# A change to a kernel

A Trainium2 kernel in raw Bass. Each change is traced through the code before it is run; then its result is given, and at the end why.

## The kernel

This version passes the check below. Parts that the changes do not touch are left out, as marked.

~~~python
from contextlib import ExitStack
import concourse.bass as bass
from concourse import mybir
F32 = mybir.dt.float32
F32R = mybir.dt.float32r
BF16 = mybir.dt.bfloat16
I32 = mybir.dt.int32
U32 = mybir.dt.uint32
U8 = mybir.dt.uint8
ALU = mybir.AluOpType
ACT = mybir.ActivationFunctionType
AX = mybir.AxisListType
ds = bass.ds
P = 128
D = 128
Q = 1024
QT = Q // P
HALF = Q // 2
HEADS = 16
DH = D // HEADS
KEYS = 6404
PAIR = 640
NBLK = PAIR // P
NP = -(-KEYS // PAIR)
# ... lines 25 to 27 left out
MIN_PAIRS = 2
PROD = 4 * DH
STACK = (slice(0, 64), slice(64, P))
PRODUCTS = (1, 64 + 3)
MAXROWS = slice(0, 100, 33)
PENROWS = (34, 65)
DIRECT = 2
# ... lines 35 to 41 stand in the diff
HALFT = KPAD // 2
E = 8
# ... lines 44 to 47 left out
VW = DH + 1
def decoder_layer(nc, t, out):
    ctx = ExitStack()
    with ctx:
        def sb(name, shape, dt=F32):
            return ctx.enter_context(nc.sbuf_tensor(name, shape, dt))
# ... lines 54 to 57 left out
        def dram(name, shape, dt=F32):
            return nc.dram_tensor(name, shape, dt, kind="Internal").ap()
        x = sb("x", [P, QT, D])
        xT = sb("xT", [P, Q])
        wq_s, wo_s = sb("wq_s", [P, D]), sb("wo_s", [P, D])
        wq_x, wk_x, wv_x, wo_x = (sb(n, [P, D]) for n in ("wq_x", "wk_x", "wv_x", "wo_x"))
# ... lines 64 to 70 stand in the diff
        qcon = sb("qcon", [P, DIRECT])
# ... lines 72 to 78 stand in the diff
        ident = sb("ident", [P, P])
        sel = sb("sel", [P, 8, HEADS, DH])
        penI = sb("penI", [P, P], BF16)
        ones = sb("ones", [P, P], BF16)
        onesf = sb("onesf", [P, P])
        orow = sb("orow", [1, P])
        zerof = sb("zerof", [P, (HEADS - DIRECT) * HALF * 4 // P])
        zrow = sb("zrow", [P, 256], BF16)
        wrow = sb("wrow", [P, 512], BF16)
# ... lines 88 to 90 left out
        Qs = sb("Qs", [P, HEADS, HALF], F32R)
# ... lines 92 to 101 left out
        mxc = sb("mxc", [P, 2, 2 * NP, QT])
# ... lines 103 to 113 left out
        steer = sb("steer", [1, 4], I32)
        sc1 = sb("sc1", [P, 8])
# ... lines 116 to 119 left out
        lg = sb("lg", [P, 6, QT, E])
# ... lines 121 to 140 left out
        qlow = {a: r[:, Q:2 * Q] for a, r in (("s", vroom), ("x", xroom))}
        qhigh = {a: r[:, 2 * Q:3 * Q].bitcast(F32R) for a, r in (("s", vroom), ("x", xroom))}
# ... lines 143 to 145 left out
        kz, khi = vroom[:, 5 * Q:6 * Q], vroom[:, 6 * Q:7 * Q].bitcast(F32R)
        aT, coefT = prob[:, 0, :], prob[0:E, 1, :]
# ... lines 148 to 165 stand in the diff
        for a_ in "sx":
            for n_ in ("q0_ready q0_hi q0_z q0_stack q_ready q_full q_high q_low q_out q_in0 q_in row_ready row_free "
                       "mx mx_split mx_turned mx_copied max_in0 max_in1 col_ready exp pv o_copied "
                       "o_in0 o_in1 o_back rden spread aT y res stats var std x xT xT_copied").split():
                sems[f"{a_}_{n_}"] = sem(f"{a_}_{n_}")
        def S(name):
            return sems[name]
        block = ctx.enter_context(nc.Block())
        def half_rows(repeated, f):
# ... lines 175 to 182 stand in the diff
        def wait_count(eng, semaphore, value):
# ... lines 184 to 193 left out
        def _(sp):
            def load(dst, src, name):
                sp.dma_start(dst, src).then_inc(S(name), 16)
            def row(name):
                return t[name].rearrange("(o f) -> o f", o=1)
            for h in range(2):
                load(xT[:, h * HALF:(h + 1) * HALF], t["xT"][:, h * HALF:(h + 1) * HALF], "in_xT")
# ... lines 201 to 206 stand in the diff
            load(Qs[34:35, DIRECT:HEADS, :].bitcast(F32).rearrange("o h q -> o (h q)"), onesf[:, 0:later], "pen_rows")
            load(Qs[64:66, DIRECT:HEADS, :].bitcast(F32).rearrange("o h q -> o (h q)"), onesf[:, 0:2 * later], "pen_rows")
# ... lines 209 to 218 stand in the diff
                load(Qs[MAXROWS, h, :].bitcast(F32).rearrange("o (t f) -> o t f", f=P), mxr[:, h % 2, :],
# ... lines 220 to 229 left out
            def o_back(a):
                for par in range(2):
                    sp.wait_ge(S(f"{a}_o_in{par}"), 16 * (HEADS // 2 - 1))
                h = HEADS - 2
# ... lines 234 to 253 stand in the diff
                if h == 2:
                    load(down[:, :], row("countdown").to_broadcast([P, NP]), "in_w")
# ... lines 256 to 258 left out
                if h == 3:
                    load(bv_x[:, :], t["bv_x"].rearrange("(p o) -> p o", o=1), "in_w")
                    load(wo_x[:, :], t["wo_x"], "in_w")
                    load(wr[:, :], t["wr"], "in_w")
                    load(br[:, :], row("br").to_broadcast([P, E]), "in_w")
# ... lines 264 to 271 stand in the diff
            p0 = sp.snap(sp.value_load(steer[0:1, 0:1], min_val=0, max_val=NP - MIN_PAIRS))
            n = sp.snap(sp.value_load(steer[0:1, 1:2], min_val=MIN_PAIRS, max_val=NP))
            n1 = sp.snap(sp.value_load(steer[0:1, 3:4], min_val=MIN_PAIRS - 1, max_val=NP - 1))
            load(ctxn[:, 1, :], t["ctxT"][:, ds(sp.snap(nc.s_assert_within(p0, 0, NP - 1)) * PAIR, PAIR)], "ctx_in1")
            sp.wait_ge(S("pen_made"), 1)
            load(pd.rearrange("o (a b) -> (o a) b", b=P), penr[:, :], "pen_out")
            def k_out(c, key):
# ... lines 279 to 307 left out
            sp.sem_inc(S("kl_in"), 48)
            sp.wait_ge(S("kl_clean"), 1)
            load(Qs[MAXROWS, DIRECT:HEADS, :].bitcast(F32).rearrange("o h q -> o (h q)"), zerof[:, :], "x_max_zero")
            with sp.Fori(0, n) as i:
                load_k(i, pair(i), 0)
# ... lines 313 to 323 stand in the diff
                        if h + 2 < HEADS:
# ... lines 325 to 339 left out
        def _(pool):
            g_ = nc.gpsimd
            pool.sem_inc(S("kl_free"), RS)
# ... lines 343 to 354 left out
            g_.memset(ones[:, :], 1.0).then_inc(S("cst"), 1)
            g_.memset(zrow[:, :], 0.0).then_inc(S("cst"), 1)
            g_.memset(eps[:, :], EPS).then_inc(S("cst"), 1)
            def low_q(a):
                for h in range(2):
                    w = slice(h * HALF, (h + 1) * HALF)
                    pool.wait_ge(S(a + "_q_full"), h + 1)
# ... lines 362 to 371 stand in the diff
                    pool.wait_ge(S("mask_used"), m - 1)
                pool.dma_start(maskI[m % 2], t["mask"][q * P:(q + 1) * P, w * HALFT:(w + 1) * HALFT]) \
                    .then_inc(S(f"mask_in{m % 2}"), 16)
            low_q("s")
# ... lines 376 to 382 stand in the diff
                pool.wait_ge(S(f"mask_in{m % 2}"), 16 * (m // 2 + 1))
# ... lines 384 to 398 left out
            pool.wait_ge(S("parts_known"), 1)
            g_.tensor_copy(big[:, 0:KL_W].bitcast(F32), rowk[:, 2:3].to_broadcast([P, KL_W])).then_inc(S("kl_clean"), 1)
            g_.tensor_copy(sel[:, :, :, :], ident[:, :].rearrange("p (h j) -> p j h", j=8).unsqueeze(3)
                           .to_broadcast([P, 8, HEADS, DH])).then_inc(S("sel_made"), 1)
            pool.wait_ge(S("s_q_out"), 32)
            g_.tensor_copy(Vx[:, :, :, DH:VW], real[:, :].unsqueeze(2).unsqueeze(3).to_broadcast([P, NB, HEADS, 1])) \
                .then_inc(S("vx_ones"), 1)
            g_.memset(mxc[:, :, :, :], LOWEST).then_inc(S("mx_init"), 1)
            pool.wait_ge(S("steered"), 1)
            n = pool.snap(pool.value_load(steer[0:1, 1:2], min_val=MIN_PAIRS, max_val=NP))
# ... lines 409 to 415 stand in the diff
                    pool.wait_ge(S("x_mx_turned"), h)
                parts = finx[:, :].rearrange("p (f t) -> p f t", f=2)
                g_.tensor_copy(mxh[:, :, 0, :], parts).then_inc(S("x_mx_part"), 1)
                pool.wait_ge(S("x_mx_part"), h + 1)
# ... lines 420 to 439 left out
                pool.sem_inc(S("kl_free"), 1)
# ... lines 441 to 454 left out
            def stream(gen):
# ... lines 456 to 472 left out
                def rows_alone(U, i):
                    rows_main(U)
                    if gen:
# ... lines 476 to 488 stand in the diff
                split_max(0)
                for g in range(HEADS):
                    T0 = pool.snap(n * g)
                    with pool.Fori(0, n1) as i:
                        T = pool.snap(T0 + i)
                        step(g, T, i, pool.snap(T + n + 1) if g + 1 < HEADS else None, pool.snap(i + 1), pool.snap(i + 1), None)
                    step(g, pool.snap(T0 + n1), n1, pool.snap(T0 + 2 * n) if g + 2 < HEADS else None, 0,
# ... lines 496 to 504 stand in the diff
                stream(False)
        @block.vector
        def _(dve):
# ... lines 508 to 513 left out
                dve.wait_ge(S("dve_chain"), marked[0])
# ... lines 515 to 520 stand in the diff
            dve.wait_ge(S("in_w0"), 16 * 4)
# ... lines 522 to 543 left out
            dve.sem_inc(S("parts_known"), 1)
# ... lines 545 to 556 left out
            dve.sem_inc(S("bias_moved"), 1)
# ... lines 558 to 612 left out
            def steering():
# ... lines 614 to 630 left out
                ch(v.tensor_tensor(sc1[:, 6:7], sc1[:, 6:7], sc1[:, 2:3], ALU.max))
                ch(v.tensor_scalar(sc1[:, 6:7], sc1[:, 6:7], float(MIN_PAIRS), None, ALU.max))
                ch(v.tensor_scalar(sc1[:, 7:8], sc1[:, 6:7], -1.0, float(NP), ALU.mult, ALU.add))
                ch(v.tensor_copy(steer[0:1, 0:1], sc1[0:1, 7:8]))
                ch(v.tensor_copy(steer[0:1, 1:2], sc1[0:1, 6:7]))
                ch(v.tensor_scalar(steer[0:1, 3:4], sc1[0:1, 6:7], -1.0, None, ALU.add))
                v.tensor_copy(steer[0:1, 2:3], sc1[0:1, 5:6]).then_inc(S("steered"), 1)
                ch(v.tensor_scalar(sc1[:, 0:1], sc1[:, 5:6], -PENALTY, PENALTY, ALU.mult, ALU.add))
                v.tensor_scalar(penr[:, :], M[0:NB, 192:192 + P], 0.0, sc1[0:NB, 0:1], ALU.is_equal, ALU.mult) \
                    .then_inc(S("pen_made"), 1)
                repeat_first("x", wq_x)
                v.tensor_scalar(bq["x"][:, :], bq["x"][:, :], SCALE, None, ALU.mult).then_inc(S("w0_ready"), 1)
            steering()
            dve.wait_ge(S("steered"), 1)
            n = dve.snap(dve.value_load(steer[0:1, 1:2], min_val=MIN_PAIRS, max_val=NP))
            n1 = dve.snap(dve.value_load(steer[0:1, 3:4], min_val=MIN_PAIRS - 1, max_val=NP - 1))
            p0 = dve.snap(dve.value_load(steer[0:1, 0:1], min_val=0, max_val=NP - MIN_PAIRS))
            def keys_of_pair(c, i):
                dve.wait_ge(S("x_k_ready"), i + 1)
                if c and not isinstance(i, int):
                    dve.wait_ge(S("kd_out"), i * 64)
                v.tensor_scalar(kx_f[c][:, :], RT[1][:, 0:PAIR], bk_x[:, 0:1], None, ALU.add).then_inc(S("x_k_f"), 1)
                v.tensor_scalar(kx_hi[c][:, :], RT[1][:, 0:PAIR], bk_x[:, 0:1], None, ALU.add).then_inc(S("x_k_hi"), 1)
# ... lines 654 to 660 left out
            v.tensor_copy(Vx[:, NB - NBLK:NB - 1, :, 0:DH], RT[0][:, 512:1024].rearrange("p (b h d) -> p b h d", b=NBLK - 1, d=DH))
# ... lines 662 to 670 stand in the diff
            def half_of(h):
                return slice(4 * h, 4 * h + 4), slice(h * HALF, (h + 1) * HALF)
# ... lines 673 to 704 left out
            dve.sem_inc(S("bias_moved"), 1)
# ... lines 706 to 708 left out
            dve.wait_ge(S("mx_init"), 1)
            dve.sem_inc(S("x_row_free"), 2)
            def row_max(h, i, U):
                parity = h % 2
                for u in range(RU):
                    dve.wait_ge(S("x_row_ready"), U * RU + (u + 1 + RU))
                    if u < 4:
# ... lines 716 to 724 stand in the diff
                with dve.Fori(0, n) as i:
                    row_max(h, i, dve.snap(U0 + i))
                dve.wait_ge(S("x_row_free"), dve.snap(n * (RU * (h + 1)) + 2))
                if h:
# ... lines 729 to 735 stand in the diff
                return a.unsqueeze(2).to_broadcast([P, QT, E])
# ... lines 737 to 745 left out
            dve.wait_ge(S("router_exp"), 1)
# ... lines 747 to 757 stand in the diff
                for e in range(E // 2):
                    for r in range(2):
# ... lines 760 to 762 left out
                        col = 4 * ((u // 2) % 2) + e
                        v.scalar_tensor_tensor(
                            out=x[:, q, :], in0=RT[(u // 2) % 2][:, r * 512 + e * D:r * 512 + (e + 1) * D],
                            scalar=lg[:, 5, q, col:col + 1], in1=x[:, q, :],
# ... lines 767 to 772 stand in the diff
                normalised("f", h, outs, "out_done")
        @block.scalar
        def _(act):
            def std(a, h):
                act.wait_ge(S(a + "_var"), 4 * h + 4)
                act.wait_ge(S("cst"), 8)
# ... lines 779 to 785 left out
            def first_query(a, h):
                act.wait_ge(S(a + "_q0_ready"), h + 1)
                src = (ST[0], O)[h]
# ... lines 789 to 801 left out
            def max_copy(a, h, bank):
                act.wait_ge(S(a + "_mx_turned"), h + 1)
                if h >= 2:
                    act.wait_ge(S(f"{a}_max_in{h % 2}"), 16 * (h // 2))
                nc.scalar.copy(mxr[:, h % 2, :], ST[bank][0:16, 0:P]).then_inc(S(a + "_mx_copied"), 1)
            def copy_o(a, g, pv):
                act.wait_ge(S(a + "_pv"), pv)
                if g >= 2:
                    act.wait_ge(S(f"{a}_o_in{g % 2}"), 16 * (g // 2))
                nc.scalar.copy(osb[:, g % 2, :], O[:, 0:256]).then_inc(S(a + "_o_copied"), 1)
# ... lines 812 to 826 left out
            for h in range(2):
                w = slice(h * HALF, (h + 1) * HALF)
                act.wait_ge(S("s_k_ready"), h + 1)
                nc.scalar.activation(khi[:, w], ST[1 + h][:, :], ACT.Identity, bias=krep[:, 0:1]).then_inc(S("s_k_hi"), 1)
            first_query("s", 1)
            act.wait_ge(S("bq_scaled"), 1)
            queries("s", 0)
# ... lines 834 to 852 stand in the diff
            n = act.snap(act.value_load(steer[0:1, 1:2], min_val=MIN_PAIRS, max_val=NP))
            n1 = act.snap(act.value_load(steer[0:1, 3:4], min_val=MIN_PAIRS - 1, max_val=NP - 1))
            p0 = act.snap(act.value_load(steer[0:1, 0:1], min_val=0, max_val=NP - MIN_PAIRS))
            act.wait_ge(S("vx_ones"), 1)
            with act.Fori(0, n1) as i:
                act.wait_ge(S("x_v_ready"), act.snap(i + 2))
# ... lines 859 to 874 left out
            def step_exp(T, k):
                act.wait_ge(S("x_col_ready"), T * NCOL + (k + 1 + NCOL))
                b = k // 2
                if k % 2 == 0:
                    act.wait_ge(S("x_pv"), T * NBLK + (b + 1))
                nc.scalar.activation(prob[:, b, (k % 2) * HALF:(k % 2 + 1) * HALF], ST[BANK[k]][:, :], ACT.Exp) \
                    .then_inc(S("x_exp"), 1)
# ... lines 882 to 890 stand in the diff
                        step_exp(T, k)
                    step_exp(T_next, 0)
                    step_exp(T_next, 1)
# ... lines 894 to 900 stand in the diff
# ... lines 901 to 908 left out
            for h in range(2):
                nc.scalar.copy(coefT[:, h * HALF:(h + 1) * HALF], ST[1 + h][0:E, :]).then_inc(S("coefT_copied"), 1)
# ... lines 911 to 914 left out
        def _(pe):
            mmul = nc.tensor.matmul
# ... lines 917 to 922 stand in the diff
                    if a == "s":
                        mmul(O[r, 0:1], half_rows(bkr[:, :, :], f), orow[:, 0:1], start=True, stop=True)
                    for h in range(DIRECT):
                        mm = mmul(O[r, 1 + h:2 + h], half_rows(bq0[a][:, h, :, :], f), orow[:, 0:1],
                                  start=True, stop=True)
                mm.then_inc(S("bias_ready"), 1)
            def project_q0(a, h):
                o = (ST[0], O)[h]
                for f in range(2):
                    mm = mmul(o[64 * f:64 * f + 64, :], half_rows(wq0[a][:, h, :, :], f),
                              xT[:, f * HALF:(f + 1) * HALF], start=True, stop=True)
                mm.then_inc(S(a + "_q0_ready"), 1)
# ... lines 935 to 940 stand in the diff
            pe.wait_ge(S("in_xT"), 32)
            project_q0("s", 0)
            for h in range(2):
                for f in range(2):
                    mm = mmul(ST[1 + h][64 * f:64 * f + 64, :], half_rows(wkr[:, :, :], f),
                              xT[:, h * HALF:(h + 1) * HALF], start=True, stop=True)
                mm.then_inc(S("s_k_ready"), 1)
            pe.wait_ge(S("bias_moved"), 1)
            project_q0("s", 1)
            def project_values_s(b0, b1):
# ... lines 951 to 953 left out
                for b in range(b0, b1):
                    mm = mmul(ST[2][:, b * DH:(b + 1) * DH], xT[:, b * P:(b + 1) * P], wv_s[:, :], start=True, stop=True)
                if b1 == QT:
                    mm.then_inc(S("s_v_ready"), 1)
            def turn_max(a, h, bank):
                pe.wait_ge(S(a + "_mx_split"), h + 1)
                nc.tensor.transpose(ST[bank][0:16, 0:P],
                                    mxh[:, :, :, :].bitcast(F32).rearrange("p f k t -> p (f k t)"), ident[:, :]) \
                    .then_inc(S(a + "_mx_turned"), 1)
            def have_max(a, g):
                pe.wait_ge(S(f"{a}_max_in{g % 2}"), 16 * (g // 2 + 1))
            def have_queries(a, h):
                if h < DIRECT:
                    pe.wait_ge(S(a + "_q0_stack"), h + 1)
                if h == DIRECT:
# ... lines 969 to 977 stand in the diff
                mmul(O[:, 0:256], zrow[:, 0:P], zrow[:, :], start=True, stop=False, skip_group_check=True)
            def add_values(v, slot):
                for q in range(4):
                    mm = mmul(O[32 * q:32 * q + VW, 0:256], v, prob[:, slot, q * 256:(q + 1) * 256],
# ... lines 982 to 1009 left out
            def self_values(c):
                g, b = c // SELF_U, c % SELF_U
                if c == 0:
                    pe.wait_ge(S("vs_made"), 1)
                if b == 0:
                    clear_o("s", g)
                pe.wait_ge(S("s_exp"), 2 * c + 2)
                add_values(Vs[:, b, :], c % SLOTS).then_inc(S("s_pv"), 1)
# ... lines 1018 to 1033 left out
            for r in range(SELF_U + LA):
# ... lines 1035 to 1044 left out
                if r == 1:
# ... lines 1046 to 1051 stand in the diff
                self_col(c, 0)
                if r < HEADS * SELF_U:
                    self_row(r, 1)
# ... lines 1055 to 1067 stand in the diff
                    sum_flags()
                if c == 123:
                    pe.wait_ge(S("in_w"), 16 * 13)
                    pe.wait_ge(S("ctx_in0"), 16)
                    pair_keys(0)
                    pair_values(RT[1][:, PAIR:PAIR + D], 0, NBLK - 1).then_inc(S("x_k_ready"), 1)
                if c == 124:
# ... lines 1075 to 1090 stand in the diff
                pe.wait_ge(S("x_k_f"), i + 1)
# ... lines 1092 to 1094 left out
                for b in range(NBLK):
                    mm = pair_values(ST[b // 4][:, (b % 4) * D:(b % 4 + 1) * D], 1, b)
                mm.then_inc(S("x_v_ready"), 1)
            def project_out(a, w):
                pe.wait_ge(S("sel_made"), 1)
                pe.wait_ge(S(a + "_rden"), 1)
                for j in range(8):
                    mm = mmul(RT[0][:, j * P:(j + 1) * P], sel[:, j, :, :].rearrange("p h d -> p (h d)"), rden[:, :],
# ... lines 1103 to 1112 stand in the diff
                    pe.wait_ge(S(a + "_x"), 4 * h + 4)
                    for q in range(4 * h, 4 * h + 4):
                        mm = nc.tensor.transpose(RT[0][:, q * P:(q + 1) * P], x[:, q, :], ident[:, :])
                    mm.then_inc(S(a + "_xT"), 1)
# ... lines 1117 to 1120 left out
            pe.wait_ge(S("w0_ready"), 2)
# ... lines 1122 to 1126 left out
                project_q0("x", h)
# ... lines 1128 to 1156 stand in the diff
                        pe.wait_ge(S("kcb"), T + 1)
                        if gen:
                            pe.wait_ge(S("gcol_ready"), T * 2 + 2)
                    if k == 4:
                        pe.wait_ge(S("kca"), T + 1)
                    if done is not None:
                        pe.wait_ge(S("x_exp"), done)
                    o = ST[BANK[k]]
                    mm = mmul(o[:, :], Kc[STACK[f], b, :], Qs[STACK[f], g, :],
                              start=True, stop=not gen, skip_group_check=True)
                    if gen:
                        for q in range(4):
                            mm = mmul(o[:, q * P:(q + 1) * P], gcol[:, 4 * f + q, b * P:(b + 1) * P], penI[:, :],
                                      start=False, stop=(q == 3), skip_group_check=True)
                    mm.then_inc(S("x_col_ready"), 1)
                    if gen and k == NCOL - 1:
                        pe.drain().then_inc(S("gcol_free"), 1)
                def values(g, T, b, done):
                    if b in (0, 3):
                        pe.wait_ge(S("vsb" if b else "vsa"), T + 1)
                    if done is not None:
                        pe.wait_ge(S("x_exp"), done)
                    add_values(vst[:, b, :], b).then_inc(S("x_pv"), 1)
# ... lines 1180 to 1201 stand in the diff
                    if g != g_before:
# ... lines 1203 to 1223 stand in the diff
                have_queries("x", 1)
# ... lines 1225 to 1227 left out
                for g in range(HEADS):
                    T0 = pe.snap(n * g)
# ... lines 1230 to 1299 left out
~~~

## The check

Each version is built for the chip and then run in the instruction-level simulator with its race detector on. The run must end, and the outputs must be finite and agree with the reference within bounds. A version can fail by a data race, a semaphore race, a deadlock, NaN or inf, wrong values, a read of memory that it has not written, or a refusal by the build. The simulator fills memory that was never written with NaN and refuses most reads of bytes that still belong to an earlier tile.

## Change 1, to the kernel above

~~~diff
--- before.py
+++ after.py
@@ -35,7 +35,8 @@
 RU = 6
 RS = NP + 2
 NCOL = 2 * NBLK
-BANK = (0, 1, 2, 0, 1, 2, 0, 1, 2, 1)
+BANK = (2, 0, 1, 2, 0, 1, 0, 2, 0, 1)
+AGAIN = tuple(min(d for d in range(1, NCOL) if BANK[k - d] == BANK[k]) for k in range(NCOL))
 SELF_U = 8
 LA = 7
 SLOTS = 5
@@ -64,7 +65,7 @@
         wk_s, wv_s = sb("wk_s", [P, DH]), sb("wv_s", [P, DH])
         bqrow = {a: sb(f"bqrow_{a}", [1, D]) for a in "sx"}
         bkrow = sb("bkrow", [1, DH])
-        bv_x, bvr = sb("bv_x", [P, 1]), sb("bvr", [P, P])
+        bv_x = sb("bv_x", [P, 1])
         krep = sb("krep", [P, 1])
         qrep = {a: sb(f"qrep_{a}", [P, DIRECT]) for a in "sx"}
         kcon = sb("kcon", [P, 1])
@@ -72,7 +73,7 @@
         bq = {a: sb(f"bq_{a}", [P, 1]) for a in "sx"}
         bk_x = sb("bk_x", [P, 1])
         bv_s = sb("bv_s", [P, DH])
-        bo = sb("bo", [P, D])
+        bo = {a: sb(f"bo_{a}", [1, D]) for a in "sx"}
         wkr, bkr = sb("wkr", [P, 9, DH]), sb("bkr", [1, 9, DH])
         wq0 = {a: sb(f"wq0_{a}", [P, DIRECT, 9, DH]) for a in "sx"}
         bq0 = {a: sb(f"bq0_{a}", [1, DIRECT, 9, DH]) for a in "sx"}
@@ -148,18 +149,18 @@
         kx_f, kx_lo = [kx_fa, prob[:, 3, 0:PAIR]], [kx_la, prob[:, 4, 0:PAIR]]
         kx_hi = [kx_ha, xroom[:, 0:PAIR].bitcast(F32R)]
         outs = prob[:, 2, :].rearrange("p (t d) -> p t d", d=D)
-        qd = {a: dram(f"qd_{a}", [2, D, Q]) for a in "sx"}
+        qd = {a: dram(f"qd_{a}", [2, DH, HEADS, Q]) for a in "sx"}
         kd, pd = dram("kd", [HEADS, PROD, KPAD]), dram("pd", [1, KPAD])
         od = {a: dram(f"od_{a}", [HEADS, 4, 32, 256]) for a in "sx"}
         RT = [ps(f"RT{n}", [P, Q]) for n in range(2)]
         ST = [ps(f"ST{n}", [P, 512]) for n in range(3)]
         O = ps("O", [P, 512])
         sems = {n_: sem(n_) for n_ in (
-            "in_xT in_w0 in_r in_w in_bo bo_added cst0 cst q_clean pen_rows bias_ready bias_moved parts_known "
-            "w0_ready sel_made bq_scaled s_k_ready s_k_hi s_k_z s_k_stack s_v_ready vs_ones vs_made "
+            "in_xT in_w0 in_r in_w in_bo cst0 cst q_clean pen_rows bias_ready bias_moved parts_known "
+            "w0_ready warm sel_made bq_scaled s_k_ready s_k_hi s_k_z s_k_stack s_v_ready vs_ones vs_made "
             "mask_in0 mask_in1 mask_used mask_added mask_counts counted flags flag_sums steered pen_made "
             "ctx_in0 ctx_in1 x_k_ready x_k_f x_k_hi x_k_lo kd_out pen_out x_v_ready vx_ones vx_made "
-            "kl_in kl_clean kl_free krm krt kca kcb vsa vsb mx_init bv_wide bv_out bo_whole x_mx_part x_max_zero "
+            "kl_in kl_clean kl_free krm krt kca kcb vsa vsb mx_init bv_out bo_whole x_mx_part x_max_zero "
             "grow_in grow_ready grow_free gcol_in gcol_ready gcol_free dve_chain passed "
             "we_in logits shifted router_exp coef coefT coefT_copied y_all y_bias f_sum f_stats f_var f_std "
             "out_done stored").split()}
@@ -175,8 +176,8 @@
             first = (DH - PRODUCTS[f]) % DH
             return repeated.rearrange("p r d -> p (r d)")[:, first:first + 64]
         def q_part(a, f, b, h0, h1):
-            r = PRODUCTS[f] + b * DH
-            return (Qs[r:r + DH, h0:h1, :].bitcast(F32), qd[a][b % 2].rearrange("(h d) q -> d h q", d=DH)
+            r = PRODUCTS[f] + 2 * b * DH
+            return (Qs[r:r + 2 * DH, h0:h1, :].bitcast(F32), qd[a].rearrange("p d h q -> (p d) h q")
                     [:, h0:h1, f * HALF:(f + 1) * HALF])
         def at(eng, value):
             return value if isinstance(value, int) else eng.snap(value)
@@ -201,6 +202,9 @@
             load(wv_s[:, :], t["wv_s"], "in_r")
             load(bq["s"][:, :], t["bq_s"].rearrange("(p o) -> p o", o=1), "in_r")
             load(bv_s[:, :], row("bv_s").to_broadcast([P, DH]), "in_r")
+            load(bo["s"][:, :], row("bo_s"), "in_bo")
+            load(bo["x"][:, :], row("bo_x"), "in_bo")
+            load(x[:, :, :], t["x"].rearrange("(t p) d -> p t d", p=P), "in_bo")
             sp.wait_ge(S("cst"), 3)
             sp.wait_ge(S("q_clean"), 2)
             later = (HEADS - DIRECT) * HALF // P
@@ -209,10 +213,10 @@
             def stack_q(a):
                 for k in range(2):
                     sp.wait_ge(S(a + ("_q_high", "_q_low")[k]), 2)
-                    load(qd[a][k], (qhigh[a].bitcast(F32), qlow[a])[k], a + "_q_out")
+                    load(qd[a][k].rearrange("d h q -> h d q"), (qhigh[a].bitcast(F32), qlow[a])[k], a + "_q_out")
                 sp.wait_ge(S(a + "_q_out"), 32)
                 for h in range(2):
-                    for b in range(4):
+                    for b in range(2):
                         load(*q_part(a, h, b, DIRECT, 4), a + "_q_in0")
             def max_rows(a, h):
                 sp.wait_ge(S(a + "_mx_copied"), h + 1)
@@ -234,20 +238,22 @@
                 for q in range(4):
                     load(aTr[0:h * DH, q * 256:(q + 1) * 256], od[a][0:h, q, 0:DH, :], a + "_o_back")
                 load(den[0:h * DH, :], od[a][0:h, :, DH, :], a + "_o_back")
-            def more_queries(a):
+            def more_queries(a, h):
+                if h > 4:
+                    sp.wait_ge(S(a + "_q_in"), 16 * (h - 4))
                 for f in range(2):
-                    for b in range(4):
-                        load(*q_part(a, f, b, 4, HEADS), a + "_q_in")
+                    for b in range(2):
+                        load(*q_part(a, f, b, h, h + 4), a + "_q_in")
             stack_q("s")
             max_rows("s", 0)
-            more_queries("s")
-            load(x[:, :, :], t["x"].rearrange("(t p) d -> p t d", p=P), "in_bo")
-            load(bo[:, :], row("bo_s").to_broadcast([P, D]), "in_bo")
+            more_queries("s", 4)
             for h in range(HEADS):
                 if h:
                     max_rows("s", h)
                 if h >= 2:
                     o_rows("s", h - 2)
+                if h in (1, 2):
+                    more_queries("s", 4 + 4 * h)
                 if h == 1:
                     for n_, b_ in (("wo_s", wo_s), ("wq_x", wq_x), ("wk_x", wk_x), ("wv_x", wv_x)):
                         load(b_[:, :], t[n_], "in_w")
@@ -264,14 +270,12 @@
                     load(be[:, :], t["be"], "in_w")
                 if h == 4:
                     load(ctxn[:, 0, :], t["ctxT"][:, KPAD - PAIR:KPAD], "ctx_in0")
-                    sp.wait_ge(S("bo_added"), 1)
-                    load(bo[:, :], row("bo_x").to_broadcast([P, D]), "in_bo")
             o_back("s")
             o_rows("s", HEADS - 2)
             sp.wait_ge(S("steered"), 1)
             p0 = sp.snap(sp.value_load(steer[0:1, 0:1], min_val=0, max_val=NP - MIN_PAIRS))
             n = sp.snap(sp.value_load(steer[0:1, 1:2], min_val=MIN_PAIRS, max_val=NP))
-            n1 = sp.snap(sp.value_load(steer[0:1, 3:4], min_val=MIN_PAIRS - 1, max_val=NP - 1))
+            n1 = sp.snap(n - 1)
             load(ctxn[:, 1, :], t["ctxT"][:, ds(sp.snap(nc.s_assert_within(p0, 0, NP - 1)) * PAIR, PAIR)], "ctx_in1")
             sp.wait_ge(S("pen_made"), 1)
             load(pd.rearrange("o (a b) -> (o a) b", b=P), penr[:, :], "pen_out")
@@ -313,11 +317,12 @@
             for i in range(2):
                 load_k(sp.snap(n + i), pair(i), PROD)
             stack_q("x")
-            more_queries("x")
             for h in range(HEADS):
                 max_rows("x", h)
                 if h >= 2:
                     o_rows("x", h - 2)
+                if h < 3:
+                    more_queries("x", 4 + 4 * h)
                 if h + 1 < HEADS:
                     with sp.Fori(0, n1) as i:
                         r0 = (h + 1) * PROD
@@ -362,10 +367,6 @@
                     pool.wait_ge(S(a + "_q_high"), h + 1)
                     g_.tensor_tensor(qlow[a][:, w], qfull[a][:, w], qhigh[a][:, w].bitcast(F32), ALU.subtract) \
                         .then_inc(S(a + "_q_low"), 1)
-            def add_bo(have):
-                pool.wait_ge(S("in_bo"), have)
-                g_.tensor_tensor(x[:, :, :], x[:, :, :], bo[:, :].unsqueeze(1).to_broadcast([P, QT, D]), ALU.add) \
-                    .then_inc(S("bo_added"), 1)
             def load_mask(m):
                 q, w = m // 2, m % 2
                 if m >= 2:
@@ -376,7 +377,6 @@
             pool.wait_ge(S("s_max_in0"), 16)
             for m in range(2):
                 load_mask(m)
-            add_bo(32)
             for m in range(2 * QT):
                 q, w = m // 2, m % 2
                 sums = acc8[:, w * HALFT:(w + 1) * HALFT]
@@ -406,10 +406,9 @@
             g_.memset(mxc[:, :, :, :], LOWEST).then_inc(S("mx_init"), 1)
             pool.wait_ge(S("steered"), 1)
             n = pool.snap(pool.value_load(steer[0:1, 1:2], min_val=MIN_PAIRS, max_val=NP))
-            n1 = pool.snap(pool.value_load(steer[0:1, 3:4], min_val=MIN_PAIRS - 1, max_val=NP - 1))
+            n1 = pool.snap(n - 1)
             general = pool.snap(pool.value_load(steer[0:1, 2:3], min_val=0, max_val=1))
             p0 = pool.snap(pool.value_load(steer[0:1, 0:1], min_val=0, max_val=NP - MIN_PAIRS))
-            low_q("x")
             def split_max(h):
                 pool.wait_ge(S("x_mx"), h + 1)
                 if h:
@@ -476,13 +475,14 @@
                         gen_fetch(grow, "grow", U, i)
                     rows_tail(U)
                 if gen:
-                    pool.wait_ge(S("x_q_in0"), 16 * 8)
-                    pool.wait_ge(S("x_q_in"), 16 * 8)
+                    pool.wait_ge(S("x_q_out"), 32)
                     pool.wait_ge(S("x_q0_stack"), DIRECT)
                     pool.sem_inc(S("grow_free"), 1)
                     pool.sem_inc(S("gcol_free"), 1)
                     gen_fetch(gcol, "gcol", 0, 0)
-                with pool.Fori(0, n) as i:
+                rows_alone(0, 0)
+                low_q("x")
+                with pool.Fori(1, n) as i:
                     rows_alone(i, i)
                 rows_alone(n, 0)
                 cols_first(0)
@@ -496,9 +496,6 @@
                          0 if g + 1 < HEADS else None, g + 1)
             pool.wait_ge(S("vx_ones"), 1)
             wait_count(pool, S("vx_made"), n)
-            pool.wait_ge(S("s_xT"), 2)
-            pool.wait_ge(S("bo_whole"), 1)
-            add_bo(48)
             with pool.If(general == 1):
                 stream(True)
             with pool.Else():
@@ -515,6 +512,7 @@
             def ch(ins):
                 mark(ins)
                 settle()
+            v.memset(wrow[:, :], 1.0).then_inc(S("warm"), 1)
             v.memset(Qs[:, DIRECT:8, :].bitcast(F32), 0.0).then_inc(S("q_clean"), 1)
             v.memset(orow[:, :], 1.0)
             v.memset(Vs[:, :, :], 1.0).then_inc(S("vs_ones"), 1)
@@ -633,7 +631,6 @@
                 ch(v.tensor_scalar(sc1[:, 7:8], sc1[:, 6:7], -1.0, float(NP), ALU.mult, ALU.add))
                 ch(v.tensor_copy(steer[0:1, 0:1], sc1[0:1, 7:8]))
                 ch(v.tensor_copy(steer[0:1, 1:2], sc1[0:1, 6:7]))
-                ch(v.tensor_scalar(steer[0:1, 3:4], sc1[0:1, 6:7], -1.0, None, ALU.add))
                 v.tensor_copy(steer[0:1, 2:3], sc1[0:1, 5:6]).then_inc(S("steered"), 1)
                 ch(v.tensor_scalar(sc1[:, 0:1], sc1[:, 5:6], -PENALTY, PENALTY, ALU.mult, ALU.add))
                 v.tensor_scalar(penr[:, :], M[0:NB, 192:192 + P], 0.0, sc1[0:NB, 0:1], ALU.is_equal, ALU.mult) \
@@ -643,8 +640,7 @@
             steering()
             dve.wait_ge(S("steered"), 1)
             n = dve.snap(dve.value_load(steer[0:1, 1:2], min_val=MIN_PAIRS, max_val=NP))
-            n1 = dve.snap(dve.value_load(steer[0:1, 3:4], min_val=MIN_PAIRS - 1, max_val=NP - 1))
-            p0 = dve.snap(dve.value_load(steer[0:1, 0:1], min_val=0, max_val=NP - MIN_PAIRS))
+            n1 = dve.snap(n - 1)
             def keys_of_pair(c, i):
                 dve.wait_ge(S("x_k_ready"), i + 1)
                 if c and not isinstance(i, int):
@@ -662,9 +658,8 @@
             v.tensor_copy(Vx[:, NB - 1:NB, :, 0:DH], RT[1][:, PAIR:PAIR + D].rearrange("p (b h d) -> p b h d", b=1, d=DH)) \
                 .then_inc(S("vx_made"), 1)
             dve.wait_ge(S("bv_out"), 1)
-            dve.wait_ge(S("bo_added"), 1)
             dve.wait_ge(S("in_bo"), 48)
-            v.tensor_tensor(bo[:, :], bo[:, :], RT[0][:, 0:D], ALU.add).then_inc(S("bo_whole"), 1)
+            v.tensor_tensor(bo["x"][:, :], bo["x"][:, :], RT[0][0:1, 0:D], ALU.add).then_inc(S("bo_whole"), 1)
             dve.wait_ge(S("s_pv"), HEADS * SELF_U - 2)
             with dve.Fori(0, n1) as i:
                 keys_of_pair(1, dve.snap(i + 1))
@@ -716,9 +711,9 @@
                         o = mxc[:, parity, ds(i * 2, 1), :].rearrange("p o (f t) -> p (o f) t", f=2)[:, :, u]
                         src = RT[u % 2][:, :].rearrange("p (f k) -> p f k", f=2)
                     else:
-                        f = 5 - u
-                        o = mxc[:, parity, ds(i * 2 + 1, 1), 4 * f:4 * f + 4].rearrange("p o t -> p (o t)")
-                        src = RT[u % 2][:, f * HALF:(f + 1) * HALF].rearrange("p (t k) -> p t k", t=4)
+                        o = mxc[:, parity, ds(i * 2 + 1, 1), :].rearrange("p o (f t) -> p (o f) t", f=2)[:, :, 2 * u - 8:2 * u - 6]
+                        src = RT[u % 2][:, :].rearrange("p (f k) -> p f k", f=2)[:, :, 0:2 * P] \
+                            .rearrange("p f (t k) -> p f t k", t=2)
                     v.tensor_reduce(o, src, AX.X, ALU.max).then_inc(S("x_row_free"), 1)
             for h in range(HEADS):
                 U0 = dve.snap(n * h)
@@ -729,7 +724,6 @@
                     dve.wait_ge(S("x_mx_split"), h)
                 v.tensor_reduce(finx[:, :], mxc[:, h % 2, :, :].rearrange("p c f -> p f c"), AX.X, ALU.max, negate=True) \
                     .then_inc(S("x_mx"), 1)
-            dve.wait_ge(S("bo_added"), 2)
             project_out("x")
             L = ST[0][:, 0:QT * E].rearrange("p (t e) -> p t e", e=E)
             def bc(a):
@@ -747,11 +741,6 @@
             ch(v.tensor_reduce(rsm[:, 2, :], lg[:, 2], AX.X, ALU.add))
             ch(v.reciprocal(rsm[:, 3, :], rsm[:, 2, :]))
             v.tensor_tensor(lg[:, 5], lg[:, 4], bc(rsm[:, 3, :]), ALU.mult).then_inc(S("coef"), 1)
-            for h in range(2):
-                dve.wait_ge(S("y_bias"), h + 1)
-                w = slice(4 * h, 4 * h + 4)
-                ch(v.tensor_tensor(x[:, w, :], x[:, w, :], (ST[0] if h else O)[:, :]
-                                   .rearrange("p (t d) -> p t d", d=D), ALU.add))
             done = 0
             for u in range(0, 2 * QT, 2):
                 dve.wait_ge(S("y_all"), u + 2)
@@ -767,6 +756,11 @@
                             op0=ALU.mult, op1=ALU.add).then_inc(S("f_sum"), 1)
                         done += 1
             dve.wait_ge(S("f_sum"), done)
+            for h in range(2):
+                dve.wait_ge(S("y_bias"), h + 1)
+                w = slice(4 * h, 4 * h + 4)
+                ch(v.tensor_tensor(x[:, w, :], x[:, w, :], (ST[0] if h else O)[:, :]
+                                   .rearrange("p (t d) -> p t d", d=D), ALU.add))
             for h in range(2):
                 statistics("f", h)
             for h in range(2):
@@ -834,24 +828,21 @@
             max_copy("s", 0, 2)
             for c in range(HEADS * SELF_U):
                 g, b = c // SELF_U, c % SELF_U
-                if (c + 4) % SELF_U == 0 and (c + 4) // SELF_U < HEADS:
-                    max_copy("s", (c + 4) // SELF_U, (2 * c + 1) % 3)
-                if b == 1 and g:
-                    copy_o("s", g - 1, SELF_U * g)
                 for k in range(2):
+                    if k and b == 0 and g:
+                        copy_o("s", g - 1, SELF_U * g)
+                    if k == 0 and (c + 4) % SELF_U == 0 and (c + 4) // SELF_U < HEADS:
+                        max_copy("s", (c + 4) // SELF_U, (2 * c + 1) % 3)
                     act.wait_ge(S("s_col_ready"), 2 * c + k + 1)
                     if k == 0 and c >= SLOTS:
                         act.wait_ge(S("s_pv"), c - SLOTS + 1)
                     nc.scalar.activation(prob[:, c % SLOTS, k * HALF:(k + 1) * HALF], ST[(2 * c + k) % 3][:, :], ACT.Exp) \
                         .then_inc(S("s_exp"), 1)
-                if c == HEADS * SELF_U - 5:
-                    act.wait_ge(S("in_w"), 16 * 13)
-                    nc.scalar.activation(bvr[:, :], onesf[:, :], ACT.Identity, scale=bv_x[:, 0:1]).then_inc(S("bv_wide"), 1)
             copy_o("s", HEADS - 1, SELF_U * HEADS)
             last_rows_out("s")
             act.wait_ge(S("steered"), 1)
             n = act.snap(act.value_load(steer[0:1, 1:2], min_val=MIN_PAIRS, max_val=NP))
-            n1 = act.snap(act.value_load(steer[0:1, 3:4], min_val=MIN_PAIRS - 1, max_val=NP - 1))
+            n1 = act.snap(n - 1)
             p0 = act.snap(act.value_load(steer[0:1, 0:1], min_val=0, max_val=NP - MIN_PAIRS))
             act.wait_ge(S("vx_ones"), 1)
             with act.Fori(0, n1) as i:
@@ -882,9 +873,9 @@
             for g in range(HEADS):
                 T0 = act.snap(n * g)
                 step_exp(T0, 0)
+                step_exp(T0, 1)
                 if g:
                     copy_o("x", g - 1, act.snap(T0 * NBLK + NBLK))
-                step_exp(T0, 1)
                 with act.Fori(0, n1) as i:
                     T, T_next = act.snap(T0 + i), act.snap(T0 + i + 1)
                     for k in range(2, NCOL):
@@ -894,7 +885,7 @@
                 T = act.snap(T0 + n1)
                 for k in range(2, NCOL):
                     step_exp(T, k)
-                    if k == 5 and g + 1 < HEADS:
+                    if k == 4 and g + 1 < HEADS:
                         max_copy("x", g + 1, BANK[7])
             copy_o("x", HEADS - 1, act.snap(n * (HEADS * NBLK) + NBLK))
             last_rows_out("x")
@@ -917,6 +908,9 @@
             pe.sem_inc(S("x_row_ready"), RU)
             pe.sem_inc(S("x_col_ready"), NCOL)
             pe.sem_inc(S("x_pv"), NBLK)
+            def warm_up(o, count):
+                for _ in range(count):
+                    mmul(o[:, 0:512], wrow[:, 0:P], wrow[:, :], start=True, stop=True)
             def biases(a):
                 for f in range(2):
                     r = slice(64 * f, 64 * f + 64)
@@ -935,6 +929,8 @@
             def project_q(a, w, h, bank):
                 mmul(ST[bank][:, :], w[:, :], xT[:, h * HALF:(h + 1) * HALF], start=True, stop=True) \
                     .then_inc(S(a + "_q_ready"), 1)
+            pe.wait_ge(S("warm"), 1)
+            warm_up(RT[0], 16)
             pe.wait_ge(S("cst"), 8)
             pe.wait_ge(S("w0_ready"), 1)
             biases("s")
@@ -969,9 +965,9 @@
                     if a == "x":
                         pe.wait_ge(S("x_max_zero"), 16)
                     pe.wait_ge(S("pen_rows"), 32)
-                    pe.wait_ge(S(a + "_q_in0"), 16 * 8)
-                if h == 4:
-                    pe.wait_ge(S(a + "_q_in"), 16 * 8)
+                    pe.wait_ge(S(a + "_q_in0"), 16 * 4)
+                if h >= 4 and h % 4 == 0:
+                    pe.wait_ge(S(a + "_q_in"), 16 * h)
             def clear_o(a, g):
                 if g:
                     pe.wait_ge(S(a + "_o_copied"), g)
@@ -1046,6 +1042,8 @@
                     project_q("s", wq_s, 1, 1)
                 if r in (2, 3, 4, 5):
                     project_values_s(2 * r - 4, 2 * r - 2)
+                if r >= 2:
+                    warm_up(O, 2)
             for c in range(HEADS * SELF_U):
                 r = c + SELF_U + LA
                 turn = (c + 4) % SELF_U == 0 and (c + 4) // SELF_U < HEADS
@@ -1055,13 +1053,12 @@
                 if turn:
                     pe.wait_ge(S("s_exp"), 2 * c - 1)
                     turn_max("s", (c + 4) // SELF_U, (2 * c + 1) % 3)
-                if c >= 2:
-                    self_values(c - 2)
-                if turn:
                     pe.wait_ge(S("s_mx_copied"), (c + 4) // SELF_U + 1)
                 self_col(c, 1)
                 if r < HEADS * SELF_U:
                     self_row(r, 0)
+                if c:
+                    self_values(c - 1)
                 if 115 <= c <= 120:
                     count_live((c - 115) * 10, min((c - 114) * 10, NB))
                 if c == 122:
@@ -1075,16 +1072,13 @@
                     for b in range(NBLK - 1):
                         mm = pair_values(RT[0][:, 512 + b * D:512 + (b + 1) * D], 0, b)
                     mm.then_inc(S("x_v_ready"), 1)
-            for c in (2, 1):
-                self_values(HEADS * SELF_U - c)
+            self_values(HEADS * SELF_U - 1)
+            pe.wait_ge(S("pen_made"), 1)
+            mmul(RT[0][0:1, 0:D], bv_x[:, :], wo_x[:, :], start=True, stop=True).then_inc(S("bv_out"), 1)
             pe.wait_ge(S("steered"), 1)
             n = pe.snap(pe.value_load(steer[0:1, 1:2], min_val=MIN_PAIRS, max_val=NP))
-            n1 = pe.snap(pe.value_load(steer[0:1, 3:4], min_val=MIN_PAIRS - 1, max_val=NP - 1))
+            n1 = pe.snap(n - 1)
             general = pe.snap(pe.value_load(steer[0:1, 2:3], min_val=0, max_val=1))
-            p0 = pe.snap(pe.value_load(steer[0:1, 0:1], min_val=0, max_val=NP - MIN_PAIRS))
-            pe.wait_ge(S("pen_made"), 1)
-            pe.wait_ge(S("bv_wide"), 1)
-            mmul(RT[0][:, 0:D], bvr[:, :], wo_x[:, :], start=True, stop=True).then_inc(S("bv_out"), 1)
             pe.wait_ge(S("s_exp"), 2 * HEADS * SELF_U)
             with pe.Fori(0, n1) as i:
                 pe.wait_ge(S("ctx_in1"), i * 16 + 16)
@@ -1103,10 +1097,14 @@
                               start=True, stop=True)
                     if j % 4 == 3:
                         mm.then_inc(S(a + "_spread"), 1)
+                pe.wait_ge(S("in_bo"), 48)
+                for q in range(QT):
+                    mmul(RT[1][:, q * D:(q + 1) * D], orow[:, :], bo[a][:, :], start=True, stop=False, skip_group_check=True)
                 for q in range(QT):
                     if q % 4 == 0:
                         pe.wait_ge(S(a + "_aT"), q // 4 + 1)
-                    mm = mmul(RT[1][:, q * D:(q + 1) * D], aT[:, q * P:(q + 1) * P], w[:, :], start=True, stop=True)
+                    mm = mmul(RT[1][:, q * D:(q + 1) * D], aT[:, q * P:(q + 1) * P], w[:, :], start=False, stop=True,
+                              skip_group_check=True)
                     if q % 4 == 3:
                         mm.then_inc(S(a + "_y"), 1)
                 for h in range(2):
@@ -1128,29 +1126,35 @@
             for h in range(2):
                 project_q("x", wq_x, h, 1 + h)
             def cross(gen):
-                def rows(f, u, h, U):
+                def rows(f, u, h, U, tiles=None):
+                    if tiles is None:
+                        tiles = [u] if u < 4 else [2 * u - 8, 2 * u - 7]
                     if f and u == 0:
                         pe.wait_ge(S("krm"), U + 1)
                         if gen:
                             pe.wait_ge(S("grow_ready"), U * 2 + 2)
-                    if u == 4:
+                    if f and u == 4 and tiles[0] == 0:
                         pe.wait_ge(S("krt"), U + 1)
-                    if f or u >= 4:
+                    if f and tiles[0] in (u, 2 * u - 8):
                         pe.wait_ge(S("x_row_free"), U * RU + (u + 1))
-                    for q in ([u] if u < 4 else range(4)):
+                    for q in tiles:
                         if u < 4:
                             o, w = RT[u % 2][:, f * HALF:(f + 1) * HALF], slice(0, 512)
                         else:
-                            o, w = RT[u % 2][:, f * HALF + q * P:f * HALF + (q + 1) * P], slice(512, PAIR)
+                            o, w = RT[u % 2][:, f * HALF + (q % 2) * P:f * HALF + (q % 2 + 1) * P], slice(512, PAIR)
                         mm = mmul(o, Qs[STACK[f], h, q * P:(q + 1) * P], Kr[STACK[f], w],
                                   start=True, stop=not gen, skip_group_check=True)
                         if gen:
                             mm = mmul(o, penI[:, :], grow[:, 4 * f + q, w], start=False, stop=True,
                                       skip_group_check=True)
-                    if u >= 4 or not f:
+                    if not f and tiles[-1] in (u, 2 * u - 7):
                         mm.then_inc(S("x_row_ready"), 1)
-                    if gen and u == RU - 1:
-                        pe.drain().then_inc(S("grow_free"), 1)
+                        if gen and u == RU - 1:
+                            pe.drain().then_inc(S("grow_free"), 1)
+                def rows_pairwise(h, U):
+                    for q in (2, 3):
+                        for f in (1, 0):
+                            rows(f, 5, h, U, [q])
                 def col(g, T, k, done):
                     b, f = k // 2, k % 2
                     if k == 0:
@@ -1180,22 +1184,19 @@
                 def other_blocks(g, T, h, U, h_turn):
                     e = pe.snap(T * NCOL)
                     for b in range(1, NBLK):
-                        col(g, T, 2 * b, e + (2 * b - 2))
+                        turn = b == 3 and h_turn is not None and h_turn < HEADS
+                        if turn:
+                            pe.wait_ge(S("x_exp"), e + 4)
+                            turn_max("x", h_turn, BANK[7])
+                        col(g, T, 2 * b, e + max(2 * b + 1 - AGAIN[2 * b], 0))
                         if h < HEADS:
                             rows(1, b - 1, h, U)
-                        turn = b == 3 and h_turn is not None and h_turn < HEADS
                         if turn:
-                            pe.wait_ge(S("x_exp"), e + (2 * b - 1))
-                            turn_max("x", h_turn, BANK[2 * b + 1])
-                            if h < HEADS:
-                                rows(0, b - 1, h, U)
-                            values(g, T, b - 1, e + 2 * b)
                             pe.wait_ge(S("x_mx_copied"), h_turn + 1)
-                        col(g, T, 2 * b + 1, e + (8 if b == NBLK - 1 else 2 * b - 1))
-                        if not turn:
-                            if h < HEADS:
-                                rows(0, b - 1, h, U)
-                            values(g, T, b - 1, None if b == NBLK - 1 else e + 2 * b)
+                        col(g, T, 2 * b + 1, e + (2 * b + 2 - AGAIN[2 * b + 1]))
+                        if h < HEADS:
+                            rows(0, b - 1, h, U)
+                        values(g, T, b - 1, e + 2 * b)
                 def next_blocks(g, T, h, U, g_before, T_before):
                     first = T_before is None
                     e = None if first else pe.snap(T_before * NCOL)
@@ -1203,21 +1204,24 @@
                         if h < HEADS:
                             rows(1, 4, h, U)
                         have_max("x", g)
-                    col(g, T, 0, None if first else e + (NCOL - 3))
+                    col(g, T, 0, None if first else e + (NCOL + 1 - AGAIN[0]))
                     if g == g_before and h < HEADS:
                         rows(1, 4, h, U)
-                    col(g, T, 1, None if first else e + NCOL)
+                    col(g, T, 1, None if first else e + (NCOL + 2 - AGAIN[1]))
                     if h < HEADS:
-                        rows(0, 5, h, U)
+                        rows(0, 4, h, U)
                     if not first:
-                        values(g_before, T_before, NBLK - 1, None)
+                        values(g_before, T_before, NBLK - 1, e + NCOL)
+                    if h < HEADS:
+                        rows_pairwise(h, U)
                 def rows_alone(h, U, units):
                     for u in units:
-                        if u < 4:
+                        if u < RU - 1:
                             rows(1, u, h, U)
                             rows(0, u, h, U)
                         else:
-                            rows(5 - u, u, h, U)
+                            rows_pairwise(h, U)
+                        warm_up(O, 2 if u < 4 else 1)
                 have_queries("x", 0)
                 with pe.Fori(0, n) as i:
                     rows_alone(0, i, range(RU))
~~~

### Trace

1. The hunks in order.
 - `BANK` is permuted and `AGAIN` is added. `bvr` goes; `bo` becomes two `[1, D]` rows.
 - `qd` becomes `[2, DH, HEADS, Q]`; `q_part` and `stack_q` follow. `in_bo` gets three early loads.
 - `more_queries` is split into groups of four heads. `n1` is computed from `n`.
 - Pool loses `add_bo`, and `low_q("x")` moves into `stream`.
 - DVE gains a `wrow` memset, a one-row `bo["x"]` update, a new `row_max` tail and a later `y_bias` add.
 - ACT reorders `max_copy` and `copy_o`.
 - PE gains `warm_up` (RT[0], O), a one-row `bv_out`, bias matmuls into RT[1], and new `rows`, `col` and `values` orders.

2. `AGAIN`, by hand with the wrap of negative indices: 3,3,3,3,3,3,2,4,2,4. The exponential of (T, k) brings `x_exp` to 10T+k+1. Column k needs k-d finished, so 10T+k+1-d. `e + max(2 * b + 1 - AGAIN[2 * b], 0)` and `e + (2 * b + 2 - AGAIN[2 * b + 1])` give that: k=6 waits e+5 (k=4 read), k=7 waits e+4 (k=3 read), k=9 waits e+6. Across trips, `NCOL + 1 - AGAIN[0]` = 8, which is k=7 of the old trip, bank 2. These close.

3. Does the maximum's transpose collide in ST[2]? `turn_max("x", h_turn, BANK[7])` follows `x_exp >= e + 4`, so k=3 has been read. ACT copies after k=4, and PE waits `x_mx_copied` before column 7. Column 6 uses bank 0 and needs exponential 4 only, so the ACT copy does not block it. No cycle.

4. Queries. `qd` merged as `(p d) h q` gives 16 rows, eight high then eight low. Rows 1 to 16 and 17 to 32 (67 to 98 for f=1) get what the four old loads put there. Source row h*8+d goes to qd[k][d][h], the same element. Counts: `q_in0` gets four loads, 64, and PE waits `16 * 4`. `q_in` reaches 64, 128 and 192, and PE waits `16 * h` at h=4, 8, 12. `more_queries` waits `16 * (h - 4)` first, so groups do not mix in the count.

5. Row tails. For u=4 `tiles` is [0, 1]; f=1 waits `x_row_free` because tiles[0]=0=2u-8, and f=0 signals because tiles[-1]=1=2u-7. For u=5 the pairwise order is (2,f1), (2,f0), (3,f1), (3,f0): the wait falls on the first and the increment on the last. f selects the bank of RT, so the two row tiles write different banks. DVE reads `[P, 2, 2, 128]` and writes columns 0:2 or 2:4 of each f. The pieces agree.

6. Self-attention order. At c=8g PE issues `self_col(c, 1)`, then `self_values(c - 1)`. ACT runs exponential (c, 0), then `copy_o` waiting `s_pv` 8g, which those values meet. At a turn PE waits `s_exp >= 2c - 1`, so column index 2c-2, the last user of bank (2c+1)%3, has been read. ACT copies before exponential (c, 0), and PE waits for that copy. It closes.

7. `low_q("x")` in the general branch. Pool now runs `pool.wait_ge(S("x_q_out"), 32)` before `low_q("x")`. The second 16 of `x_q_out` comes from SP's qlow load, which waits `x_q_low` 2, incremented only by that later `low_q("x")`. With `general == 1` this is a cycle. With `general == 0`, `if gen:` is skipped and `low_q("x")` runs after the first `rows_alone`, which needs nothing from it. The inputs' mask is not printed, so this fault is conditional.

8. `warm_up(O, ...)` in the cross phase. `have_queries("x", 0)` itself waits only for `x_q0_stack >= 1`, while `project_q0("x", 1)` left head 1's product in O. Is `first_query("x", 1)` ordered before the overwrite? Its body and the lines around PE's projection are left out, so a race is possible but not shown. The warm-up into RT[0] at the start precedes every reader, and `wrow` is written by the DVE memset behind `warm`.

9. Bias of the value path. `mmul(RT[0][0:1, 0:D], bv_x[:, :], wo_x[:, :])` is a [128,1] by [128,128] product giving one row; DVE adds it in partition 0 to `bo["x"]`. `in_w` 13 was waited at c == 123, and `in_bo` 48 covers all three loads. For the self pass `in_bo` 48 is waited by PE before `bo["s"]` is read. The operands are ready and legal.

10. The bias matmuls of `project_out`. RT[1] is `[P, 1024]` fp32, two banks of 512 columns. Each q takes 128 columns, so q=0..3 share bank 0 and q=4..7 share bank 1. First, `for q in range(QT): mmul(RT[1][:, q * D:(q + 1) * D], orow[:, :], bo[a][:, :], start=True, stop=False, skip_group_check=True)`. Then eight matmuls with `start=False` add `aT` times `w`.
 The Trainium skill's PSUM page states that a first matmul clears the written bits of the whole 2 KiB bank in the quadrants it writes, keeping the data, and that a later matmul without that flag overwrites where the bit is clear. Trip by trip in bank 0:
 - q=0 sets bits of columns 0:128.
 - q=1 clears the bank and sets 128:256.
 - q=2 clears again and sets 256:384.
 - q=3 clears again and sets 384:512.

 Only q=3's bits remain; in bank 1 only q=7's.

11. Second loop: q=0 finds clear bits and overwrites `bo` with the plain product; q=1 and q=2 do too. q=3 adds. q=4, 5, 6 overwrite, q=7 adds. M is 128, so all four quadrants behave alike. `skip_group_check=True` silences the group check and does not change the bits.

12. Does anything restore the bias? `add_bo` is removed, with its additions into x, and the printed lines put `bo` nowhere else. Other accumulations avoid the fault: `clear_o` starts once over its columns before adding, and the general rows start and finish each tile before the next start. So 768 of 1024 queries lose `bo_s` in the first residual, and lose `bo_x` plus `bv_x` through `wo_x` in the second. Layer normalisation does not remove a per-feature vector. The values stay finite.

13. Remaining places. The late `y_bias` addition follows `dve.wait_ge(S("f_sum"), done)`, so the same x tile is not updated by two pending instructions. `n1 = n - 1` equals the removed steer[3].

14. Ranking. The lost bias happens on every schedule and on either mask branch that reaches `project_out`. The cycle of step 7 needs a general mask; the race of step 8 rests on unseen lines. Unless the drawn biases are nearly zero, the run should end with finite values that disagree with the reference.

Verdict before the run: it gives wrong values (chance of passing: 24 in 100).

### Result

The version failed with a data race.

~~~text
RaceCondition: Single-core race (core 0)
READ(lg) without proper synchronization with prior op WRITE(lg) which is DVE instruction #544, but this READ is only synchronized with DVE instructions through #543.
Prior Instruction I-13810 : DVE TensorTensor wait:S[dve_chain]>=51 out=[dt.float32@lg_set+320:[[384, 128], [1, 64]]] in=[dt.float32@lg_set+256:[[384, 128], [1, 64]], dt.float32@rsm_set+24:[[32, 128], [1, 8], [0, 8]]] op=AluOpType.mult  update:S[coef]++1
Current Instruction I-13812 : DVE TensorScalarPtr wait:S[y_all]>=2 out=[dt.float32@x_set:[[1024, 128], [1, 128]]] in=[dt.float32@RT0_set:[[1024, 128], [1, 128]], dt.float32@lg_set+320:[[384, 128], [1, 1]], dt.float32@x_set:[[1024, 128], [1, 128]]] op0=AluOpType.mult reverse0=False op1=AluOpType.add reverse1=False apply_transpose=False is_tensor_scalar_addr=False is_scalar_tensor_tensor=True is_tensor_tensor_scan=False negate_second_output=False  update:S[f_sum]++1
~~~

## Why change 1 failed

Another version passed the same check. Against the failing version (the hunks that bear on the fault; 6 others are left out):

~~~diff
--- before.py
+++ after.py
@@ -475,13 +475,15 @@
                         gen_fetch(grow, "grow", U, i)
                     rows_tail(U)
                 if gen:
+                    low_q("x")
                     pool.wait_ge(S("x_q_out"), 32)
                     pool.wait_ge(S("x_q0_stack"), DIRECT)
                     pool.sem_inc(S("grow_free"), 1)
                     pool.sem_inc(S("gcol_free"), 1)
                     gen_fetch(gcol, "gcol", 0, 0)
                 rows_alone(0, 0)
-                low_q("x")
+                if not gen:
+                    low_q("x")
                 with pool.Fori(1, n) as i:
                     rows_alone(i, i)
                 rows_alone(n, 0)
@@ -741,6 +745,7 @@
             ch(v.tensor_reduce(rsm[:, 2, :], lg[:, 2], AX.X, ALU.add))
             ch(v.reciprocal(rsm[:, 3, :], rsm[:, 2, :]))
             v.tensor_tensor(lg[:, 5], lg[:, 4], bc(rsm[:, 3, :]), ALU.mult).then_inc(S("coef"), 1)
+            dve.wait_ge(S("coef"), 1)
             done = 0
             for u in range(0, 2 * QT, 2):
                 dve.wait_ge(S("y_all"), u + 2)
@@ -1099,10 +1104,9 @@
                         mm.then_inc(S(a + "_spread"), 1)
                 pe.wait_ge(S("in_bo"), 48)
                 for q in range(QT):
-                    mmul(RT[1][:, q * D:(q + 1) * D], orow[:, :], bo[a][:, :], start=True, stop=False, skip_group_check=True)
-                for q in range(QT):
                     if q % 4 == 0:
                         pe.wait_ge(S(a + "_aT"), q // 4 + 1)
+                    mmul(RT[1][:, q * D:(q + 1) * D], orow[:, :], bo[a][:, :], start=True, stop=False, skip_group_check=True)
                     mm = mmul(RT[1][:, q * D:(q + 1) * D], aT[:, q * P:(q + 1) * P], w[:, :], start=False, stop=True,
                               skip_group_check=True)
                     if q % 4 == 3:
~~~

DVE writes `lg[:, 5]` with `v.tensor_tensor(lg[:, 5], lg[:, 4], bc(rsm[:, 3, :]), ALU.mult).then_inc(S("coef"), 1)`, outside `ch`. This is #544; it waits `dve_chain>=51`, which covers DVE work only through #543. The next DVE compute instruction printed, the first `v.scalar_tensor_tensor`, waits only `y_all>=2` and reads `scalar=lg[:, 5, q, col:col + 1]`. The message's offset 320 is 5 × 8 × 8, the start of `lg[:, 5]`. Nothing that it waits on covers #544.

In the passing kernel the two `y_bias` additions stood between them, each inside `ch`; the `dve_chain` wait on those later DVE instructions covered #544. The change moved that loop behind the expert sums and took the waits with it.

The repair's `dve.wait_ge(S("coef"), 1)` waits on the write's own completion, so it cures the race. The rule is in the message and on the Trainium skill's VectorE page: same-engine program order does not make a read after a write safe, and a `[P,1]` statistic used as the next op's scalar was read stale. A chip can therefore be harmed, unless the `y_all` wait happens to last long enough; not run.

The trace in hindsight. Step 13 missed the fault; its sentence is true but too narrow: "The late `y_bias` addition follows `dve.wait_ge(S("f_sum"), done)`, so the same x tile is not updated by two pending instructions." It examined the loop's new place and only x. It never asked what the loop had ordered at its old place. The diff and the kernel listing together print what was needed to suspect it: the `coef` write without `ch`, the removed `ch` additions, and next a loop whose only printed wait before the read is `y_all` and which reads `lg[:, 5, ...]` as a scalar (lines 760 to 762 are left out, but the message shows no other wait on that instruction). Step 14 therefore ranked without this race.

Steps 10 to 12 follow the PSUM page's zero-region rule; the lost bias is likely a second real fault, but no result shown confirms it, because the race was reported instead of a comparison of the outputs. The passing version does not have it: each bias matmul now stands directly before its own `aT` matmul. The cycle of step 7, conditional on `general`, is also absent there, since `low_q("x")` precedes the `x_q_out` wait in that branch; its failure was not run. The race suggested in step 8 is not shown by the message.

To carry over. When a block of VectorE work is moved, list the completion waits it carried and check each earlier write whose next reader relied on them, above all a `[P,1]` scalar operand.
